# A change to a kernel

A Trainium2 kernel in Tile. Each change is traced through the code before it is run; then its result is given, and at the end why.

## The inputs

From the reference program:

~~~python
kernel_name = 'mk_conv_seq_d2_conv_nchw512_56f4fe'
~~~

The reference program's inputs, by name, type and shape:

~~~text
x: float32 [4, 512, 64, 64]
L0_conv_wq: float32 [512, 512]
L0_conv_wk: float32 [512, 512]
L0_conv_wv: float32 [512, 512]
L0_conv_dw_kernel: float32 [1536, 1, 5, 5]
L0_conv_pw_kernel: float32 [1536, 8, 1, 1]
L0_conv_proj_kernel: float32 [512, 1024, 1, 1]
L0_conv_bn_gamma: float32 [512]
L0_conv_bn_beta: float32 [512]
L0_conv_bn_mean: float32 [512]
L0_conv_bn_var: float32 [512]
L1_conv_w_branch: float32 [4, 128, 512]
L1_conv_b_branch: float32 [4, 128]
L1_conv_bn_gamma: float32 [4, 128]
L1_conv_bn_beta: float32 [4, 128]
L1_conv_w_att1: float32 [64, 512]
L1_conv_b_att1: float32 [64]
L1_conv_w_att2: float32 [512, 64]
L1_conv_b_att2: float32 [512]
L1_conv_w_fuse: float32 [512, 512]
L1_conv_b_fuse: float32 [512]
L1_conv_ln_gamma: float32 [512]
L1_conv_ln_beta: float32 [512]
~~~

## The kernel

This version passes the check below. Parts that the changes do not touch are left out, as marked.

~~~python
from contextlib import ExitStack
import concourse.bass as bass
import concourse.tile as tile
from concourse import mybir
from concourse.bass import ts
from concourse._compat import with_exitstack
F32 = mybir.dt.float32
AF = mybir.ActivationFunctionType
ALU = mybir.AluOpType
AX = mybir.AxisListType
B, C, H, W = 4, 512, 64, 64
N = H * W
P = 128
NCH = C // P
NG = 4
NJ = N // 512
WB = W + 2
KEY, VALUE, QUERY = range(3)
(V_BNG, V_BNB, V_BNM, V_BNV, V_BRB, V_BRG, V_BRBETA, V_ATT2, V_LNG, V_LNB, V_FB) = range(11)
NV = 11
ATT_EPS = 1e-15
BN0_EPS = 1e-5
BN1_SCALE = 1.0 / (1.0 + 1e-5) ** 0.5
SOBEL_EPS = 1e-8
LN_EPS = 1e-6
HB, WH = H // 2, W // 2
STRIPS = [(half, k) for half in range(2) for k in range(4)]
KV_ORDER = (1, 0, 2, 3, 4, 5, 6, 7)
Q_ORDER = (6, 7, 5, 4, 3, 2, 1, 0)
OUT_STRIPS = [(half, u, row) for half in range(2) for u in range(2) for row in range(2)]
BLOCKS = [(dx, dy) for dx in (0, -1, 1) for dy in (0, -1, 1)]
VROW = (W + 4) * 66
PATCH = 4 * 8 * 66
CONST = {}
_at = 0
for _name, _n in (("ident", P), ("bdmask", P), ("hmask", 32), ("spread", P), ("csum", P), ("jmask", 4), ("esel", 8)):
    CONST[_name] = slice(_at, _at + _n)
    _at += _n
NCONST = _at
SHARE_Y, SHARE_E, SHARE_F = 90.0, 450.0, 100.0
WAIT_Y, WAIT_E, WAIT_F = 32.0, 16.0, 26.0
FILL_Y, FILL_F = 6.9, 2.95
FILL_FIRST, FILL_ATT = 34.0, 18.0
ALONE = 10
FILL_EACH = ((NCH * NJ - ALONE) * FILL_Y + 40 * FILL_F - FILL_FIRST - FILL_ATT) / (4 * NJ // 2 - 1)
LEFT_E = 14.0
T_PROJ, T_TURN, T_SCORES, T_CONV, T_CORR, T_SMALL = 3.4, 0.5, 0.3, 9.6, 1.0, 0.9
WORK, VALS = 18, 3
def _span(d, n):
    return max(0, -d), n - max(0, d)
@with_exitstack
def conv_seq_kernel(
    ctx: ExitStack, tc, x, wqkv, dpk, wtab, proj, projc, pwk, bn0, consts, vec, watt1, batt1, watt2, wbr, wfuse, out
):
    nc = tc.nc
    const = ctx.enter_context(tc.tile_pool(name="const", bufs=1))
    small = ctx.enter_context(tc.tile_pool(name="small", bufs=2))
    psum = ctx.enter_context(tc.tile_pool(name="psum", bufs=4, space=bass.MemoryType.PSUM))
    dram = ctx.enter_context(tc.tile_pool(name="dram", bufs=2, space=bass.MemoryType.DRAM))
    front = ctx.enter_context(ExitStack())
    keep = front.enter_context(tc.tile_pool(name="keep", bufs=1))
    xst = front.enter_context(tc.tile_pool(name="xst", bufs=5))
    mini = front.enter_context(tc.tile_pool(name="mini", bufs=2))
    gw = front.enter_context(tc.tile_pool(name="gw", bufs=2))
    vals = front.enter_context(tc.tile_pool(name="vals", bufs=VALS))
    work = front.enter_context(tc.tile_pool(name="work", bufs=WORK))
    ctx.enter_context(tc.manual_schedule(engines={mybir.EngineType.PE}))
    def work_tile(name, n=512):
        return work.tile([P, 512], F32, tag="w", name=name)[:, :n]
    def ps_tile(name):
        return psum.tile([P, 512], F32, tag="ps", name=name)
    def quad_tiles(name):
        return [psum.tile([P, 512], F32, tag="quad", name=name) for _ in range(4)]
    def squares(ap):
        return ap.rearrange("p (b r x c) -> p r c x b", b=8, r=2, c=2)
    def every(ap, c):
        return ap.rearrange("p (n c) -> p c n", c=4)[:, c, :]
    def rows(ap, width=W):
        return ap.rearrange("p (r c) -> p r c", c=width)
    consts_sb = const.tile([P, NCONST], F32, name="consts_sb")
    table = {name: consts_sb[:, at] for name, at in CONST.items()}
    ident, bdmask, hmask, spread = table["ident"], table["bdmask"], table["hmask"], table["spread"]
    vec_sb = const.tile([P, NV, 4], F32, name="vec_sb")
    batt1_sb = const.tile([64, 1], F32, name="batt1_sb")
    def const_col(name, value):
        t = const.tile([P, 1], F32, name=name)
        nc.gpsimd.memset(t, value)
        return t
# ... lines 89 to 92 left out
    ones = const.tile([P, P], F32, name="ones")
    nc.gpsimd.memset(ones, 1.0)
    inps = {}
    for t in (KEY, QUERY):
        inps[t] = keep.tile([P, 4, HB + 2, WH], F32, name=f"inp{t}")
# ... lines 98 to 100 left out
    for n in range(3):
        vt = keep.tile([P, 4, 4, 33], F32, name=f"vt{n}")
        nc.gpsimd.memset(vt, 1.0)
        vts.append(vt)
    near = [dram.tile([2, H + 4, W + 4, 66], F32, name=f"near{n}", bufs=1) for n in range(2)]
    mixed = dram.tile([NG, P, C], F32, name="mixed", bufs=1)
    def near_border(v):
        zeros = vals.tile([P, PATCH], F32, name="zeros", tag="vals")
        nc.gpsimd.memset(zeros, 0.0)
        for at in (0, W + 2):
            for half in (v[0], v[1]):
                nc.sync.dma_start(
                    out=half[:, at : at + 2, :].rearrange("r x d -> r (x d)"), in_=zeros[0 : H + 4, 0:132]
                )
                nc.sync.dma_start(
                    out=half[at : at + 2, :, :].rearrange("r x d -> x r d"),
                    in_=zeros[0 : W + 4, 0:132].rearrange("p (r d) -> p r d", r=2),
                )
    inv0 = const.tile([P, 4], F32, name="inv0")
    shift0 = const.tile([P, 4], F32, name="shift0")
    inv0_row = const.tile([P, C], F32, name="inv0_row")
    scale1 = const.tile([P, 4], F32, name="scale1")
    shift1 = const.tile([P, 4], F32, name="shift1")
    fbias = const.tile([P, 4], F32, name="fbias")
# ... lines 125 to 142 left out
    def center_bias():
        fb_ps = ps_tile("fb_ps")
        nc.tensor.matmul(fb_ps[:, 0:4], lhsT=ones, rhs=vec_sb[:, V_FB, :], start=True, stop=True)
        fb_mean = const.tile([P, 1], F32, name="fb_mean")
        nc.vector.tensor_reduce(fb_mean, fb_ps[:, 0:4], AX.X, ALU.add)
        nc.vector.tensor_scalar(fb_mean, fb_mean, 1.0 / C, None, ALU.mult)
        nc.vector.tensor_scalar(fbias, vec_sb[:, V_FB, :], fb_mean, None, ALU.subtract)
    ys = [dram.tile([4, P, WB, WB], F32, name=f"y{n}", bufs=1) for n in range(2)]
    zero_row = const.tile([P, NCH, WB], F32, name="zero_row")
    nc.gpsimd.memset(zero_row, 0.0)
    def border(y):
        for r in (0, H + 1):
            nc.sync.dma_start(out=y[:, :, r, :].rearrange("c p w -> p c w"), in_=zero_row)
    xs = {}
    first = ExitStack()
    x_first = first.enter_context(tc.tile_pool(name="x_first", bufs=12, side="right"))
    class Group:
        def __init__(self, b, heads, cheads, folded, g):
            self.b, self.heads, self.cheads, self.folded, self.g = b, heads, cheads, folded, g
            self.near_dram = near[(NG * b + g) % 2]
            self.w, self.mat = {}, {}
            self.strip, self.rq, self.held, self.conv, self.near = {}, {}, {}, {}, {}
            self.nears = iter([(half, jp, b) for half in range(2) for jp in range(2) for b in range(2)])
        def load_w(self, t):
            self.w[t] = gw.tile([P, NCH, P], F32, name="w_sb", tag="w_sb", bufs=3)
            nc.sync.dma_start(out=self.w[t], in_=wqkv[self.g, t])
        def load_mat(self, t):
            dp = gw.tile([P, 4, 44], F32, name="dp_sb", tag="dp_sb", bufs=2)
            nc.sync.dma_start(out=dp, in_=dpk[self.g, t // QUERY])
            self.mat[t] = gw.tile([P, 4, 36, 8], F32, name="mat", tag="mat")
            nc.gpsimd.tensor_tensor(
                self.mat[t],
                dp[:, :, 0:36].unsqueeze(3).to_broadcast([P, 4, 36, 8]),
                dp[:, :, 36:44].unsqueeze(2).to_broadcast([P, 4, 36, 8]),
                ALU.mult,
            )
        def load_x(self, j):
            xs[self.b, j] = []
            for n in range(2):
                pool = x_first if self.b == 0 and j not in Q_ORDER[:2] else xst
                xt = pool.tile([P, 2, 512], F32, name="xt", tag="xt")
                nc.sync.dma_start(out=xt, in_=x[self.b, j, :, 2 * n : 2 * n + 2, :])
                xs[self.b, j] += [xt[:, 0, :], xt[:, 1, :]]
# ... lines 186 to 189 left out
            ps = ps_tile("proj")
# ... lines 191 to 196 left out
            s = work_tile("strip")
            nc.scalar.copy(s, ps)
            if t == QUERY:
                self.rq[j] = work_tile("rq")
# ... lines 201 to 207 left out
        def values(self, j):
            half, k = STRIPS[j]
            ps = ps_tile("val")
            for c in range(4):
                for n in range(NCH):
                    nc.tensor.matmul(
                        ps[:, ts(c, P)], lhsT=every(xs[self.b, j][n], c), rhs=self.w[VALUE][:, n, :],
                        start=(n == 0), stop=(n == NCH - 1),
                    )
            if self.b and j not in Q_ORDER[:2]:
                del xs[self.b, j]
            vt = vts[KV_ORDER.index(j) % 3]
            nc.vector.tensor_copy(
                vt.rearrange("p c q d -> p (c q) d")[:, :, 0:32], ps.rearrange("p (a d) -> p a d", d=32)
            )
            row, col = divmod(k, 2)
            for jp in range(2):
                nc.sync.dma_start(
                    out=self.near_dram[
                        jp, 2 + row + 32 * half : 2 + row + 32 * half + 32 : 2, 2 + col : 2 + col + W : 2, :
                    ].rearrange("r (x c) d -> r x c d", c=4),
                    in_=vt[:, :, 2 * jp : 2 * jp + 2, :].rearrange("p c q d -> p c (q d)"),
                )
        def turn(self, j):
            kt_ps = ps_tile("tr")
            for c in range(4):
                nc.tensor.transpose(kt_ps[:, ts(c, P)], every(self.strip[j], c), ident)
            kt = work_tile("kt")
            nc.scalar.activation(kt, kt_ps, AF.Relu)
            self.held[j] = kt, vts[KV_ORDER.index(j) % 3]
            del self.strip[j]
        def scores(self, j):
# ... lines 240 to 247 left out
            if j == KV_ORDER[0]:
                self.s = mini.tile([P, 33], F32, name="s_sb")
# ... lines 250 to 252 left out
            if j == KV_ORDER[-1]:
                self.ks = mini.tile([P, 32], F32, name="ks_sb")
                nc.vector.tensor_scalar(self.ks, hmask, self.s[:, 32:33], None, ALU.mult)
                self.sb = mini.tile([P, 4, 32], F32, name="sbd", bufs=1)
# ... lines 257 to 260 left out
        def fold_turn(self):
            t_ps = ps_tile("st")
            nc.tensor.transpose(t_ps[:, 0:P], self.sb.rearrange("p q d -> p (q d)"), ident)
            self.st = mini.tile([P, P], F32, name="stt", bufs=1)
            nc.scalar.copy(self.st, t_ps[:, 0:P])
            self.p = work_tile("p")
            nc.sync.dma_start(out=self.p, in_=proj[self.g])
        def fold(self):
            ps = ps_tile("fold")
            nc.tensor.matmul(ps, lhsT=self.st, rhs=self.p, start=True, stop=True)
            f = work_tile("f")
            nc.vector.tensor_mul(f, ps, inv0_row)
            nc.sync.dma_start(out=self.folded[0, :, self.g, :], in_=f)
        def invert(self, den):
            rec = work_tile("rec")
            nc.vector.tensor_scalar(rec, den, ATT_EPS, None, ALU.add)
            nc.vector.reciprocal(rec, rec)
            return rec
        def denominators(self, half):
            den = ps_tile("den")
            for k in range(4):
                nc.tensor.matmul(
                    den[32 * k : 32 * k + 32, :], lhsT=self.ks, rhs=self.rq[4 * half + k], start=True, stop=True
                )
            self.rec = self.invert(den)
        def spread_out(self, rec):
            banks = quad_tiles("over")
            for k in range(4):
                q = slice(32 * k, 32 * k + 32)
                nc.tensor.matmul(banks[k], lhsT=spread[q, :], rhs=rec[q, :], start=True, stop=True)
            return banks
        def divide(self, half):
            banks = self.spread_out(self.rec)
            for k in range(4):
                q = work_tile("q")
                nc.vector.tensor_mul(q, self.rq.pop(4 * half + k), banks[k])
                row, col = divmod(k, 2)
                nc.sync.dma_start(
                    out=self.heads[half, :, row, :, self.g, col, :].rearrange("u p x -> p u x"),
                    in_=q.rearrange("p (u x) -> p u x", u=2),
                )
        def convolve(self, t, half):
            banks = quad_tiles("cv")
            for n, (dx, dy) in enumerate(BLOCKS):
                c0, c1 = _span(dx, WH)
                at = 4 * (3 * (dx + 1) + dy + 1)
                r0 = 1 + 16 * half + dy
                for j in range(4):
                    for i in range(4):
                        q = slice(32 * i, 32 * i + 32)
                        nc.tensor.matmul(
                            rows(banks[i], WH)[32 * j : 32 * j + 32, :, c0:c1],
                            lhsT=self.mat[t][q, j, at : at + 4, :],
                            rhs=inps[t][q, j, r0 : r0 + 16, c0 + dx : c1 + dx],
                            start=(n == 0), stop=(n == len(BLOCKS) - 1),
                        )
            outs = []
            for i in range(4):
                o = work_tile("co")
                if t == KEY:
                    if half == 0 and i == 0:
                        self.ksum = mini.tile([P, 4, 4], F32, name="ksum")
                    for r in range(2):
                        nc.scalar.activation(
                            o.rearrange("p (r c x b) -> p r c x b", r=2, c=2, b=8)[:, r], squares(banks[i])[:, r],
                            AF.Relu, accum_out=self.ksum[:, 2 * half + r, i : i + 1],
                        )
                else:
                    nc.scalar.activation(o, banks[i], AF.Relu)
                outs.append(o)
            self.conv[t] = outs
        def conv_turn(self, half, i):
            kt_ps = ps_tile("ctr")
            for c in range(4):
                nc.tensor.transpose(kt_ps[:, ts(c, P)], self.conv[KEY][i][:, ts(c, P)], ident)
            kt = work_tile("ckt")
            nc.scalar.copy(kt, kt_ps)
            self.held["c", i] = kt
        def load_near(self, count):
            for _ in range(count):
                half, jp, b = at = next(self.nears, (None,) * 3)
                if half is not None:
                    self.near[at] = vals.tile([P, PATCH], F32, name="near", tag="vals")
                    for part in range(2):
                        v = self.near_dram[jp, 4 * (8 * half + b), 32 * part]
                        nc.sync.dma_start(
                            out=self.near[at][64 * part : 64 * part + 64, :],
                            in_=bass.AP(v.tensor, v.offset, [[4 * 66, 8], [VROW, 32], [1, 8 * 66]]),
                        )
        def correlate(self, half, jp, step):
            if step == 0:
                self.banks = [psum.tile([P, 512], F32, tag="quad", name="corr") for _ in range(2)]
            b, r = step // 2, step % 2
            v = self.near[half, jp, b].rearrange("p (r x d) -> p r x d", r=4, x=8)
            r0, r1 = (2 * r, 4) if b == 0 else (0, 2 + 2 * r)
            w0 = 4 * b + r0 - 2 * r
            for n in (2 * r, 2 * r + 1):
                c0 = 2 * (n % 2)
                for jj in range(2):
                    for i in range(4):
                        at = P * n + 32 * (2 * jp + jj)
                        nc.tensor.matmul(
                            self.banks[jj][32 * i : 32 * i + 32, 48 * w0 : 48 * (w0 + r1 - r0)],
                            lhsT=self.held["c", i][:, at : at + 32],
                            rhs=v[:, r0:r1, c0 : c0 + 6, 33 * jj + 8 * i : 33 * jj + 8 * i + 8],
                            start=(b == 0 and n == 0), stop=(b == 1 and n == 3),
                        )
            if step == 3:
                self.weigh(half, jp)
            if step % 2:
                del self.near[half, jp, b]
                self.load_near(1)
        def weigh(self, half, jp):
            if half == 0 and jp == 0:
                self.ct = mini.tile([P, 2, 4, 8], F32, name="ct", bufs=1)
            for n in range(2):
                w = work_tile("weighed", 288)
                nc.vector.tensor_mul(w, self.banks[n][:, 0:288], self.wtab[:, 2 * jp + n, :])
                nc.vector.tensor_reduce(
                    self.ct[:, half, 2 * jp + n, :], w.rearrange("p (a d) -> p d a", d=8), AX.X, ALU.add
                )
        def load_wtab(self):
            self.wtab = gw.tile([P, 4, 288], F32, name="wtab_sb", tag="wtab_sb", bufs=1)
            nc.sync.dma_start(out=self.wtab, in_=wtab[self.g])
        def load_pc(self):
            self.pc = work_tile("pc")
            if self.b:
                nc.sync.dma_start(out=self.pc, in_=mixed[self.g])
            else:
                self.rest = work_tile("projc")
                nc.sync.dma_start(out=self.rest, in_=projc[self.g])
                self.pw = mini.tile([P, 8], F32, name="pw")
                nc.sync.dma_start(out=self.pw, in_=pwk[self.g])
        def mix(self):
            if self.b:
                return
            pwb = mini.tile([P, 16, 8], F32, name="pwb", bufs=1)
            nc.vector.tensor_mul(
                pwb, bdmask.rearrange("p (h d) -> p h d", d=8), self.pw.unsqueeze(1).to_broadcast([P, 16, 8])
            )
            ps = ps_tile("mix")
            nc.tensor.matmul(ps, lhsT=pwb.rearrange("p h d -> p (h d)"), rhs=self.rest, start=True, stop=True)
            nc.scalar.copy(self.pc, ps)
            nc.sync.dma_start(out=mixed[self.g], in_=self.pc)
        def conv_sums(self):
            total = mini.tile([P, 4], F32, name="ktotal")
            nc.vector.tensor_reduce(total, self.ksum.rearrange("p a i -> p i a"), AX.X, ALU.add)
            ps = ps_tile("ksum_ps")
            nc.tensor.matmul(ps[:, 0:4], lhsT=table["csum"], rhs=total, start=True, stop=True)
            self.kc = mini.tile([P, 4, 32], F32, name="kc_sb", bufs=1)
            for i in range(4):
                nc.vector.tensor_scalar(self.kc[:, i, :], hmask, ps[:, i : i + 1], None, ALU.mult)
        def conv_weights(self):
            st = mini.tile([P, 4, 8], F32, name="cst", bufs=1)
            nc.vector.tensor_add(st, self.ct[:, 0], self.ct[:, 1])
            self.cst = mini.tile([P, 4, 4, 8], F32, name="cstw", bufs=1)
            nc.vector.tensor_mul(
                self.cst, st.unsqueeze(1).to_broadcast([P, 4, 4, 8]),
                table["jmask"].unsqueeze(2).unsqueeze(3).to_broadcast([P, 4, 4, 8]),
            )
        def conv_heads(self):
            ps = ps_tile("heads_ps")
            nc.tensor.matmul(
                ps[:, 0:8], lhsT=self.cst.rearrange("p i j d -> p (i j d)"), rhs=table["esel"], start=True, stop=True
            )
            self.csb = mini.tile([P, 16, 8], F32, name="csb", bufs=1)
            nc.vector.tensor_mul(
                self.csb, bdmask.rearrange("p (h e) -> p h e", e=8), ps[:, 0:8].unsqueeze(1).to_broadcast([P, 16, 8])
            )
        def conv_fold(self):
            ps = ps_tile("cfold")
            nc.tensor.matmul(ps, lhsT=self.csb.rearrange("p h e -> p (h e)"), rhs=self.pc, start=True, stop=True)
            self.pc = None
            f = work_tile("f")
            nc.vector.tensor_mul(f, ps, inv0_row)
            nc.sync.dma_start(out=self.folded[1, :, self.g, :], in_=f)
        def conv_denominators(self, half):
            den = ps_tile("cden")
            for i in range(4):
                nc.tensor.matmul(
                    den[32 * i : 32 * i + 32, :], lhsT=self.kc[:, i, :], rhs=self.conv[QUERY][i], start=True, stop=True
                )
            self.crec = self.invert(den)
        def conv_divide(self, half):
            banks = self.spread_out(self.crec)
            for i in range(4):
                q = work_tile("cq")
                nc.vector.tensor_mul(q, self.conv[QUERY][i], banks[i])
                nc.sync.dma_start(out=self.cheads[half, self.g, i], in_=q)
        def keys_and_values(self, before):
            def pj(t, j):
                return [(T_PROJ, lambda: self.project(KEY, KV_ORDER[j]) if t == KEY else self.values(KV_ORDER[j]))]
            def tr(j):
                return [(T_TURN, lambda: self.turn(KV_ORDER[j]))]
            def sc(j):
                return [(T_SCORES, lambda: self.scores(KV_ORDER[j]))]
            def q(method, *args):
                t = {"convolve": T_CONV, "correlate": T_CORR, "load_pc": 0.0}.get(method, T_SMALL)
                return [(t, lambda: getattr(before, method)(*args))] if before else []
            def co(jp, first):
                return q("correlate", 1, jp, first) + q("correlate", 1, jp, first + 1)
            return sum([
                pj(KEY, 0), q("conv_sums"), pj(VALUE, 0), q("divide", 0), pj(KEY, 1), pj(VALUE, 1), co(0, 0), tr(0),
                pj(KEY, 2), co(0, 2), pj(VALUE, 2), sc(0), tr(1), co(1, 0), pj(KEY, 3), co(1, 2), q("load_pc"), pj(VALUE, 3), sc(1), tr(2),
                q("convolve", QUERY, 0), pj(KEY, 4), q("mix"), q("conv_weights"), sc(2), tr(3), pj(VALUE, 4),
                q("conv_heads"), q("conv_denominators", 0), pj(KEY, 5), q("conv_fold"), q("conv_divide", 0), sc(3), tr(4),
# ... lines 467 to 470 left out
        def queries(self):
            def pj(j):
                return [(T_PROJ, lambda: self.project(QUERY, Q_ORDER[j]))]
            def cv(half):
                return [(T_CONV, lambda: self.convolve(KEY, half))]
            def ct(half, i):
                return [(T_TURN, lambda: self.conv_turn(half, i))]
            def co(jp, first):
                return [(T_CORR, lambda c=c: self.correlate(0, jp, c)) for c in (first, first + 1)]
            def own(method, *args):
                return [(T_SMALL, lambda: getattr(self, method)(*args))]
            return sum([
                pj(0), own("scores", KV_ORDER[6]), own("turn", KV_ORDER[7]), pj(1), cv(0), pj(2), own("scores", KV_ORDER[7]), ct(0, 0), ct(0, 1), pj(3),
                ct(0, 2), own("denominators", 1), ct(0, 3), own("fold_turn"), pj(4), own("divide", 1), pj(5), co(0, 0),
# ... lines 485 to 487 left out
    def project_out(b, heads, cheads, folded, side):
# ... lines 489 to 491 left out
        with ExitStack() as stack:
            pool = stack.enter_context(tc.tile_pool(name=f"Y{b}", bufs=1, side=side, reuse_waits="tile"))
            fold_sb = []
            for n in range(2):
                t = pool.tile([P, NG, C], F32, name=f"fold_sb{n}")
# ... lines 497 to 499 left out
            for n in range(2):
                t = pool.tile([P, 8, WB], F32, name=f"yt{n}")
# ... lines 502 to 504 left out
            def load(half, u, row):
                hd = []
                for g in range(2 * NG):
                    t = pool.tile([P, 512], F32, name="hd", tag="hd", bufs=11 if side == "right" else 10)
                    if g < NG:
                        nc.sync.dma_start(out=t, in_=heads[half, u, row, :, g].rearrange("p c x -> p (c x)"))
                    else:
                        for col in range(2):
                            nc.sync.dma_start(
                                out=t[:, ts(col, 256)],
                                in_=cheads[half, g - NG].rearrange("i (j m e) x -> m (i j) e x", j=4, m=4)[
                                    2 * row + col, :, :, ts(u, 256)
                                ],
                            )
                    hd.append(t)
                return hd
            def image(ap):
                return ap.rearrange("p (c r x) -> p r x c", c=2, r=8)
            for n, (half, u, row) in enumerate(OUT_STRIPS):
                hd = load(half, u, row)
                if n == 0:
                    yield WAIT_Y
                for c in range(NCH):
                    xr = pool.tile([P, 512], F32, name="xr", tag="xr", bufs=3)
                    j = 4 * half + 2 * row
                    nc.sync.dma_start(
                        out=xr.rearrange("p (c x) -> p c x", c=2),
                        in_=x[b, j : j + 2, :, c, 256 * u : 256 * u + 256].rearrange("c p x -> p c x"),
                    )
                    ps = ps_tile("yps")
                    for g in range(2 * NG):
# ... lines 536 to 538 left out
                        )
                    yt = yts[c % 2]
                    nc.vector.scalar_tensor_tensor(
                        yt[:, :, 1 : W + 1].rearrange("p r (x c) -> p r x c", c=2), image(ps),
                        shift0[:, c : c + 1], image(xr), ALU.add, ALU.add,
                    )
                    at = 1 + row + 16 * (2 * half + u)
                    nc.sync.dma_start(out=y[c, :, at : at + 15 : 2, :], in_=yt)
                    yield SHARE_Y / (NJ * NCH)
    def edge_branches(b, efs, pool_sb, side):
        y = ys[b % 2]
        with ExitStack() as stack:
            pool = stack.enter_context(tc.tile_pool(name=f"E{b}", bufs=2, side=side, reuse_waits="tile"))
            wbr_sb = pool.tile([P, 4, NCH, P], F32, name="wbr_sb", bufs=1)
# ... lines 553 to 559 left out
            def edges(u, pair):
                win = pool.tile([P, 2, (tall + 2) * WB], F32, name="win", tag="win")
# ... lines 562 to 568 left out
                maps = pool.tile([P, 4, 2, tall * WB], F32, name="maps", tag="maps", bufs=3)
                flat = maps.rearrange("p k c x -> p (k c x)")
                lap, sobel, grad = (maps[:, n, :, 0:run] for n in (0, 2, 3))
                dv = pool.tile([P, 2, 2, tall * WB], F32, name="dv", tag="dv", bufs=1)
# ... lines 573 to 579 left out
                nc.vector.tensor_add(lap, mid[:, :, 0:run], mid[:, :, 2 : run + 2])
                nc.vector.scalar_tensor_tensor(lap, mid[:, :, 1 : run + 1], -6.0, lap, ALU.mult, ALU.add)
                nc.vector.tensor_add(lap, lap, smooth[:, :, 1 : run + 1])
                lap2 = pool.tile([P, 2, run], F32, name="lap2", tag="lap2", bufs=1)
                nc.scalar.activation(lap2, lap, AF.Square)
                first, second = (
                    maps[:, n : n + 2].rearrange("p k c x -> p (k c) x")[:, :, 0:run] for n in (0, 2)
                )
# ... lines 588 to 596 left out
            def product(ps, k, c, maps):
                nc.tensor.matmul(
                    rows(ps), lhsT=wbr_sb[:, k, c, :], rhs=rows(maps[:, slot[k], c % 2, :], WB)[:, :, 0:W],
                    start=(c == 0), stop=(c == NCH - 1),
                )
            def store(u, ks, parts):
                o = pool.tile([P, 2, wide], F32, name="ef_o", tag="ef_o")
                for n, k in enumerate(ks):
                    nc.scalar.activation(
                        o[:, n, :], parts[n], AF.Gelu,
                        bias=shift1[:, k : k + 1], scale=scale1[:, k : k + 1], accum_out=pool_sb[:, k, u : u + 1],
                    )
                at, step = wide * u % 512, ks[1] - ks[0]
                nc.scalar.dma_start(out=efs[wide * u // 512][:, ks[0] : ks[1] + 1 : step, at : at + wide], in_=o)
            def branches(u, ks, maps):
                bank = ps_tile("br")
                parts = [bank[:, 0:wide], bank[:, wide : 2 * wide]]
                for n, k in enumerate(ks):
                    for c in range(NCH):
                        product(parts[n], k, c, maps[c // 2])
                store(u, ks, parts)
# ... lines 618 to 647 left out
    def fuse_out(b, efs, pool_sb, side):
        y = ys[b % 2]
        with ExitStack() as stack:
            pool = stack.enter_context(tc.tile_pool(name=f"F{b}", bufs=2, side=side, reuse_waits="tile"))
            wf_sb = pool.tile([P, NCH, C], F32, name="wf_sb", bufs=1)
            nc.sync.dma_start(out=wf_sb, in_=wfuse)
            watt1_sb = pool.tile([P, NCH, 64], F32, name="watt1_sb", tag="sq", bufs=3)
            nc.sync.dma_start(out=watt1_sb, in_=watt1)
            watt2_sb = pool.tile([64, C], F32, name="watt2_sb", tag="sq", bufs=3)
            nc.sync.dma_start(out=watt2_sb, in_=watt2)
            wf_mean = small.tile([P, NCH], F32, name="wf_mean")
            nc.vector.tensor_reduce(wf_mean, wf_sb, AX.X, ALU.add)
            nc.vector.tensor_scalar(wf_mean, wf_mean, 1.0 / C, None, ALU.mult)
            yield 0.0
            pooled = small.tile([P, 4], F32, name="pooled")
# ... lines 663 to 671 left out
            hid = small.tile([64, 1], F32, name="hid")
# ... lines 673 to 677 left out
            att = small.tile([P, 4], F32, name="att")
# ... lines 679 to 684 left out
            yield 8.0
            share = SHARE_F / (NJ * 5)
            late = b >= B - 2
            pieces = [(j, 0, 512) for j in range(NJ)]
            if b == B - 1:
                pieces[-1:] = [(NJ - 1, 0, 256), (NJ - 1, 256, 512)]
            def fuse(c, ef, zs, total, n):
                ps = ps_tile("zps")[:, :n]
                for k in range(4):
                    nc.tensor.matmul(ps, lhsT=wf_sb[:, k, ts(c, P)], rhs=ef[k], start=(k == 0), stop=(k == 3))
                sq = total if c == 0 else pool.tile([P, 512], F32, name="sq", tag="sq", bufs=3)[:, :n]
                nc.scalar.activation(sq, ps, AF.Square, bias=fbias[:, c : c + 1])
                z = pool.tile([P, 512], F32, name="z", tag="z", bufs=8 if late else 6)[:, :n]
                if b == B - 2:
# ... lines 699 to 704 left out
            def norm(piece, zs, total):
# ... lines 706 to 709 left out
                rstd = pool.tile([P, 512], F32, name="rstd", tag="rstd", bufs=1)[:, :n]
# ... lines 711 to 713 left out
                for c in range(NCH):
                    z = zs[c]
                    yr = pool.tile([P, 8 * WB], F32, name="yr", tag="yr")[:, : high * WB]
# ... lines 717 to 726 left out
            for piece in pieces + [None]:
                if piece:
                    j, first, end = piece
                    n = end - first
                    ef = []
                    for k in range(4):
                        t = pool.tile([P, 512], F32, name="ef", tag="ef", bufs=8)[:, :n]
                        nc.sync.dma_start(out=t, in_=efs[j][:, k, first:end])
                        ef.append(t)
                    zs = []
                    total = pool.tile([P, 512], F32, name="total", tag="total")[:, :n]
# ... lines 738 to 754 left out
    def stages(b, heads, cheads, folded, side="right"):
        efs = [dram.tile([P, 4, 512], F32, name=f"ef{j}") for j in range(NJ)]
        pool_sb = small.tile([P, 4, 2 * NJ if side == "right" else NJ], F32, name="pool_sb")
        return [
            project_out(b, heads, cheads, folded, side), edge_branches(b, efs, pool_sb, side),
            fuse_out(b, efs, pool_sb, side),
        ]
    groups = []
    for b in range(B):
        heads = dram.tile([2, 2, 2, P, NG, 2, 256], F32, name="heads")
        cheads = dram.tile([2, NG, 4, P, 512], F32, name="cheads")
        folded = dram.tile([2, P, NG, C], F32, name="folded")
        groups += [Group(b, heads, cheads, folded, g) for g in range(NG)]
    behind, due = [], [0.0]
    def advance(share):
        due[0] += share
        while behind and due[0] > 0:
            step = next(behind[0], None)
            if step is None:
                behind.pop(0)
            else:
                due[0] -= step
        if not behind:
            due[0] = 0.0
    def run(steps):
        for t, step in steps:
            step()
            advance(t * pace)
# ... lines 783 to 811 left out
    for method, args in (
        ("load_pc", ()), ("conv_sums", ()), *(("correlate", (1, 0, c)) for c in range(4)), ("divide", (0,)),
        *(("correlate", (1, 1, c)) for c in range(4)), ("convolve", (QUERY, 0)), ("mix", ()), ("conv_weights", ()),
        ("conv_denominators", (0,)), ("conv_heads", ()), ("conv_fold", ()), ("conv_divide", (0,)),
        ("convolve", (QUERY, 1)), ("conv_denominators", (1,)), ("conv_divide", (1,)),
# ... lines 817 to 832 left out
    def fill(much):
        nonlocal spent, given
        given += much
        while rest and spent < given:
            spent += FILL_Y if rest[0] is projected else FILL_F
            if next(rest[0], None) is None:
                if rest.pop(0) is projected:
                    next(fused)
# ... lines 841 to 846 left out
    for _ in range(3):
# ... lines 848 to 850 left out
        for _ in stage:
            pass
def kernel(**inputs):
# ... lines 854 to 858 left out
    wqkv = np.concatenate([a["L0_conv_wq"], a["L0_conv_wk"], a["L0_conv_wv"]], axis=0)
    wqkv = wqkv[order]
    wqkv = wqkv.reshape(NG, 3, P, NCH, P).transpose(0, 1, 4, 3, 2)
    dw = a["L0_conv_dw_kernel"].reshape(3 * C, 5, 5)[order].reshape(NG, 3, 4, 4, 8, 5, 5)
    dwk = np.zeros((NG, 3, 4, 8, 2, 2, 4, 3, 3, 2, 2), dw.dtype)
    for at in np.ndindex(2, 2, 3, 3, 2, 2):
        row, col, dx, dy, m_row, m_col = at
# ... lines 866 to 870 left out
    pwk = pw.transpose(0, 1, 3, 5, 2, 4)[:, [KEY, QUERY]]
    pwk = np.broadcast_to(pwk[:, :, :, :, None], (NG, 2, 4, 8, 4, 4, 8))
    pwk = pwk.reshape(NG, 2, P, 4, 8)
    dpk = np.concatenate([dwk, pwk], axis=4)
    wtab = np.zeros((NG, 4, 2, 2, 8, 4, 6, 6, 8), dw.dtype)
# ... lines 876 to 879 left out
    wtab = wtab.reshape(NG, P, 4, 288)
    pwv = pw[:, VALUE].transpose(0, 2, 1, 3, 4).reshape(NG, P, 8)
    proj = a["L0_conv_proj_kernel"].reshape(C, 2 * NG, P).transpose(1, 2, 0)
    projc = proj[NG:].reshape(NG, 4, 4, 8, C).transpose(0, 2, 1, 3, 4).reshape(NG, P, C)
    bn0 = np.stack([a["L0_conv_bn_gamma"], a["L0_conv_bn_var"]])
    bn0 = np.broadcast_to(bn0[:, None], (2, P, C))
# ... lines 886 to 903 left out
    vec = np.stack([a[n].reshape(4, P) for n in names]).transpose(2, 0, 1)
    arrays = {
        "x": a["x"].reshape(B, NCH, P, 2, 16, 2, WH, 2).transpose(0, 3, 5, 7, 2, 1, 4, 6).reshape(B, NJ, P, NCH, 512),
        "wqkv": wqkv,
        "dpk": dpk,
        "wtab": wtab,
        "proj": proj[:NG],
        "projc": projc,
# ... lines 912 to 923 left out
    for name, v in arrays.items():
        v = np.ascontiguousarray(v)
        sent[f"in_{name}"] = v
        args.append(nc.dram_tensor(f"in_{name}", v.shape, mybir.dt.from_np(v.dtype), kind="ExternalInput").ap())
    args.append(nc.dram_tensor("out_0", (B, NCH, P, N), F32, kind="ExternalOutput").ap())
# ... lines 929 to 933 left out
~~~

## The check

Each version is built for the chip and then run in the instruction-level simulator with its race detector on. The run must end, and the outputs must be finite and agree with the reference within bounds. A version can fail by a data race, a semaphore race, a deadlock, NaN or inf, wrong values, a read of memory that it has not written, or a refusal by the build. The simulator fills memory that was never written with NaN and refuses most reads of bytes that still belong to an earlier tile. Tile gives a tile its slot at its first write; tiles of one tag take their slots in the order in which the code first writes them, while other ready work may be reordered; a deadlock over slots is found when the kernel is built.

## Change 1, to the kernel above

~~~diff
--- before.py
+++ after.py
@@ -29,8 +29,8 @@
 Q_ORDER = (6, 7, 5, 4, 3, 2, 1, 0)
 OUT_STRIPS = [(half, u, row) for half in range(2) for u in range(2) for row in range(2)]
 BLOCKS = [(dx, dy) for dx in (0, -1, 1) for dy in (0, -1, 1)]
-VROW = (W + 4) * 66
-PATCH = 4 * 8 * 66
+PIX = 4 * 33
+PATCH = 4 * 8 * PIX
 CONST = {}
 _at = 0
 for _name, _n in (("ident", P), ("bdmask", P), ("hmask", 32), ("spread", P), ("csum", P), ("jmask", 4), ("esel", 8)):
@@ -45,12 +45,12 @@
 FILL_EACH = ((NCH * NJ - ALONE) * FILL_Y + 40 * FILL_F - FILL_FIRST - FILL_ATT) / (4 * NJ // 2 - 1)
 LEFT_E = 14.0
 T_PROJ, T_TURN, T_SCORES, T_CONV, T_CORR, T_SMALL = 3.4, 0.5, 0.3, 9.6, 1.0, 0.9
-WORK, VALS = 18, 3
+WORK, VALS = 16, 2
 def _span(d, n):
     return max(0, -d), n - max(0, d)
 @with_exitstack
 def conv_seq_kernel(
-    ctx: ExitStack, tc, x, wqkv, dpk, wtab, proj, projc, pwk, bn0, consts, vec, watt1, batt1, watt2, wbr, wfuse, out
+    ctx: ExitStack, tc, x, xrow, wqkv, dpk, wtab, proj, projc, pwk, bn0, consts, vec, watt1, batt1, watt2, wbr, wfuse, out
 ):
     nc = tc.nc
     const = ctx.enter_context(tc.tile_pool(name="const", bufs=1))
@@ -73,8 +73,6 @@
         return [psum.tile([P, 512], F32, tag="quad", name=name) for _ in range(4)]
     def squares(ap):
         return ap.rearrange("p (b r x c) -> p r c x b", b=8, r=2, c=2)
-    def every(ap, c):
-        return ap.rearrange("p (n c) -> p c n", c=4)[:, c, :]
     def rows(ap, width=W):
         return ap.rearrange("p (r c) -> p r c", c=width)
     consts_sb = const.tile([P, NCONST], F32, name="consts_sb")
@@ -102,19 +100,15 @@
         vt = keep.tile([P, 4, 4, 33], F32, name=f"vt{n}")
         nc.gpsimd.memset(vt, 1.0)
         vts.append(vt)
-    near = [dram.tile([2, H + 4, W + 4, 66], F32, name=f"near{n}", bufs=1) for n in range(2)]
+    near = [dram.tile([H + 4, W + 4, PIX], F32, name=f"near{n}", bufs=1) for n in range(2)]
     mixed = dram.tile([NG, P, C], F32, name="mixed", bufs=1)
     def near_border(v):
         zeros = vals.tile([P, PATCH], F32, name="zeros", tag="vals")
         nc.gpsimd.memset(zeros, 0.0)
         for at in (0, W + 2):
-            for half in (v[0], v[1]):
+            for ap in (v[:, at : at + 2, :], v[at : at + 2, :, :].rearrange("r x d -> x r d")):
                 nc.sync.dma_start(
-                    out=half[:, at : at + 2, :].rearrange("r x d -> r (x d)"), in_=zeros[0 : H + 4, 0:132]
-                )
-                nc.sync.dma_start(
-                    out=half[at : at + 2, :, :].rearrange("r x d -> x r d"),
-                    in_=zeros[0 : W + 4, 0:132].rearrange("p (r d) -> p r d", r=2),
+                    out=ap, in_=zeros[0 : H + 4, 0 : 2 * PIX].rearrange("p (n d) -> p n d", n=2)
                 )
     inv0 = const.tile([P, 4], F32, name="inv0")
     shift0 = const.tile([P, 4], F32, name="shift0")
@@ -161,8 +155,8 @@
             self.b, self.heads, self.cheads, self.folded, self.g = b, heads, cheads, folded, g
             self.near_dram = near[(NG * b + g) % 2]
             self.w, self.mat = {}, {}
-            self.strip, self.rq, self.held, self.conv, self.near = {}, {}, {}, {}, {}
-            self.nears = iter([(half, jp, b) for half in range(2) for jp in range(2) for b in range(2)])
+            self.strip, self.rq, self.held, self.conv, self.near, self.banks = {}, {}, {}, {}, {}, {}
+            self.nears = iter([(half, b) for half in range(2) for b in range(2)])
         def load_w(self, t):
             self.w[t] = gw.tile([P, NCH, P], F32, name="w_sb", tag="w_sb", bufs=3)
             nc.sync.dma_start(out=self.w[t], in_=wqkv[self.g, t])
@@ -211,7 +205,7 @@
             for c in range(4):
                 for n in range(NCH):
                     nc.tensor.matmul(
-                        ps[:, ts(c, P)], lhsT=every(xs[self.b, j][n], c), rhs=self.w[VALUE][:, n, :],
+                        ps[:, ts(c, P)], lhsT=xs[self.b, j][n][:, ts(c, P)], rhs=self.w[VALUE][:, n, :],
                         start=(n == 0), stop=(n == NCH - 1),
                     )
             if self.b and j not in Q_ORDER[:2]:
@@ -221,17 +215,16 @@
                 vt.rearrange("p c q d -> p (c q) d")[:, :, 0:32], ps.rearrange("p (a d) -> p a d", d=32)
             )
             row, col = divmod(k, 2)
-            for jp in range(2):
+            for y in range(4):
+                at = 2 + row + 2 * y + 32 * half
                 nc.sync.dma_start(
-                    out=self.near_dram[
-                        jp, 2 + row + 32 * half : 2 + row + 32 * half + 32 : 2, 2 + col : 2 + col + W : 2, :
-                    ].rearrange("r (x c) d -> r x c d", c=4),
-                    in_=vt[:, :, 2 * jp : 2 * jp + 2, :].rearrange("p c q d -> p c (q d)"),
+                    out=self.near_dram[at : at + 25 : 8, 2 + col : 2 + col + W : 2, :].rearrange("c x d -> x c d"),
+                    in_=vt[32 * y : 32 * y + 32].rearrange("p c q d -> p c (q d)"),
                 )
         def turn(self, j):
             kt_ps = ps_tile("tr")
             for c in range(4):
-                nc.tensor.transpose(kt_ps[:, ts(c, P)], every(self.strip[j], c), ident)
+                nc.tensor.transpose(kt_ps[:, ts(c, P)], self.strip[j][:, ts(c, P)], ident)
             kt = work_tile("kt")
             nc.scalar.activation(kt, kt_ps, AF.Relu)
             self.held[j] = kt, vts[KV_ORDER.index(j) % 3]
@@ -338,20 +331,20 @@
             self.held["c", i] = kt
         def load_near(self, count):
             for _ in range(count):
-                half, jp, b = at = next(self.nears, (None,) * 3)
+                half, b = at = next(self.nears, (None,) * 2)
                 if half is not None:
                     self.near[at] = vals.tile([P, PATCH], F32, name="near", tag="vals")
                     for part in range(2):
-                        v = self.near_dram[jp, 4 * (8 * half + b), 32 * part]
+                        v = self.near_dram[4 * (8 * half + b), 32 * part]
                         nc.sync.dma_start(
                             out=self.near[at][64 * part : 64 * part + 64, :],
-                            in_=bass.AP(v.tensor, v.offset, [[4 * 66, 8], [VROW, 32], [1, 8 * 66]]),
+                            in_=bass.AP(v.tensor, v.offset, [[4 * PIX, 8], [(W + 4) * PIX, 32], [1, 8 * PIX]]),
                         )
-        def correlate(self, half, jp, step):
-            if step == 0:
-                self.banks = [psum.tile([P, 512], F32, tag="quad", name="corr") for _ in range(2)]
-            b, r = step // 2, step % 2
-            v = self.near[half, jp, b].rearrange("p (r x d) -> p r x d", r=4, x=8)
+        def correlate(self, half, b, step):
+            jp, r = divmod(step, 2)
+            if b == 0 and r == 0:
+                self.banks[jp] = [psum.tile([P, 512], F32, tag="quad", name="corr") for _ in range(2)]
+            v = self.near[half, b].rearrange("p (r x d) -> p r x d", r=4, x=8)
             r0, r1 = (2 * r, 4) if b == 0 else (0, 2 + 2 * r)
             w0 = 4 * b + r0 - 2 * r
             for n in (2 * r, 2 * r + 1):
@@ -360,22 +353,22 @@
                     for i in range(4):
                         at = P * n + 32 * (2 * jp + jj)
                         nc.tensor.matmul(
-                            self.banks[jj][32 * i : 32 * i + 32, 48 * w0 : 48 * (w0 + r1 - r0)],
+                            self.banks[jp][jj][32 * i : 32 * i + 32, 48 * w0 : 48 * (w0 + r1 - r0)],
                             lhsT=self.held["c", i][:, at : at + 32],
-                            rhs=v[:, r0:r1, c0 : c0 + 6, 33 * jj + 8 * i : 33 * jj + 8 * i + 8],
+                            rhs=v[:, r0:r1, c0 : c0 + 6, 33 * (2 * jp + jj) + 8 * i : 33 * (2 * jp + jj) + 8 * i + 8],
                             start=(b == 0 and n == 0), stop=(b == 1 and n == 3),
                         )
+            if b == 1 and r == 1:
+                self.weigh(half, jp)
             if step == 3:
-                self.weigh(half, jp)
-            if step % 2:
-                del self.near[half, jp, b]
+                del self.near[half, b]
                 self.load_near(1)
         def weigh(self, half, jp):
             if half == 0 and jp == 0:
                 self.ct = mini.tile([P, 2, 4, 8], F32, name="ct", bufs=1)
             for n in range(2):
                 w = work_tile("weighed", 288)
-                nc.vector.tensor_mul(w, self.banks[n][:, 0:288], self.wtab[:, 2 * jp + n, :])
+                nc.vector.tensor_mul(w, self.banks[jp][n][:, 0:288], self.wtab[:, 2 * jp + n, :])
                 nc.vector.tensor_reduce(
                     self.ct[:, half, 2 * jp + n, :], w.rearrange("p (a d) -> p d a", d=8), AX.X, ALU.add
                 )
@@ -457,8 +450,8 @@
             def q(method, *args):
                 t = {"convolve": T_CONV, "correlate": T_CORR, "load_pc": 0.0}.get(method, T_SMALL)
                 return [(t, lambda: getattr(before, method)(*args))] if before else []
-            def co(jp, first):
-                return q("correlate", 1, jp, first) + q("correlate", 1, jp, first + 1)
+            def co(b, first):
+                return q("correlate", 1, b, first) + q("correlate", 1, b, first + 1)
             return sum([
                 pj(KEY, 0), q("conv_sums"), pj(VALUE, 0), q("divide", 0), pj(KEY, 1), pj(VALUE, 1), co(0, 0), tr(0),
                 pj(KEY, 2), co(0, 2), pj(VALUE, 2), sc(0), tr(1), co(1, 0), pj(KEY, 3), co(1, 2), q("load_pc"), pj(VALUE, 3), sc(1), tr(2),
@@ -475,8 +468,8 @@
                 return [(T_CONV, lambda: self.convolve(KEY, half))]
             def ct(half, i):
                 return [(T_TURN, lambda: self.conv_turn(half, i))]
-            def co(jp, first):
-                return [(T_CORR, lambda c=c: self.correlate(0, jp, c)) for c in (first, first + 1)]
+            def co(b, first):
+                return [(T_CORR, lambda c=c: self.correlate(0, b, c)) for c in (first, first + 1)]
             def own(method, *args):
                 return [(T_SMALL, lambda: getattr(self, method)(*args))]
             return sum([
@@ -518,19 +511,13 @@
                             )
                     hd.append(t)
                 return hd
-            def image(ap):
-                return ap.rearrange("p (c r x) -> p r x c", c=2, r=8)
             for n, (half, u, row) in enumerate(OUT_STRIPS):
                 hd = load(half, u, row)
                 if n == 0:
                     yield WAIT_Y
                 for c in range(NCH):
                     xr = pool.tile([P, 512], F32, name="xr", tag="xr", bufs=3)
-                    j = 4 * half + 2 * row
-                    nc.sync.dma_start(
-                        out=xr.rearrange("p (c x) -> p c x", c=2),
-                        in_=x[b, j : j + 2, :, c, 256 * u : 256 * u + 256].rearrange("c p x -> p c x"),
-                    )
+                    nc.sync.dma_start(out=xr, in_=xrow[b, n, :, c, :])
                     ps = ps_tile("yps")
                     for g in range(2 * NG):
                         nc.tensor.matmul(
@@ -539,8 +526,9 @@
                         )
                     yt = yts[c % 2]
                     nc.vector.scalar_tensor_tensor(
-                        yt[:, :, 1 : W + 1].rearrange("p r (x c) -> p r x c", c=2), image(ps),
-                        shift0[:, c : c + 1], image(xr), ALU.add, ALU.add,
+                        yt[:, :, 1 : W + 1].rearrange("p r (x c) -> p r x c", c=2),
+                        ps.rearrange("p (c r x) -> p r x c", c=2, r=8), shift0[:, c : c + 1],
+                        xr.rearrange("p (r x c) -> p r x c", c=2, r=8), ALU.add, ALU.add,
                     )
                     at = 1 + row + 16 * (2 * half + u)
                     nc.sync.dma_start(out=y[c, :, at : at + 15 : 2, :], in_=yt)
@@ -730,7 +718,7 @@
                     n = end - first
                     ef = []
                     for k in range(4):
-                        t = pool.tile([P, 512], F32, name="ef", tag="ef", bufs=8)[:, :n]
+                        t = pool.tile([P, 512], F32, name="ef", tag="ef", bufs=8 if late else 7)[:, :n]
                         nc.sync.dma_start(out=t, in_=efs[j][:, k, first:end])
                         ef.append(t)
                     zs = []
@@ -904,6 +892,7 @@
     vec = np.stack([a[n].reshape(4, P) for n in names]).transpose(2, 0, 1)
     arrays = {
         "x": a["x"].reshape(B, NCH, P, 2, 16, 2, WH, 2).transpose(0, 3, 5, 7, 2, 1, 4, 6).reshape(B, NJ, P, NCH, 512),
+        "xrow": a["x"].reshape(B, NCH, P, 4, 8, 2, W).transpose(0, 3, 5, 2, 1, 4, 6).reshape(B, NJ, P, NCH, 512),
         "wqkv": wqkv,
         "dpk": dpk,
         "wtab": wtab,
~~~

### Trace

1. The diff in order.
   - Constants: `PIX = 4*33 = 132`; `PATCH` 2112 → 4224 floats; `WORK` 18 → 16; `VALS` 3 → 2.
   - Signature gains `xrow`; `every` is removed.
   - `near` becomes two DRAM tiles `[68, 68, 132]`; `near_border` has two DMAs per `at`.
   - `Group.__init__`: `banks` is a dict, `nears` has four `(half, b)` entries.
   - `values`: contiguous lhsT slices and four stores by `y`. `turn`: contiguous slices.
   - `load_near`: a patch holds all four 33-wide blocks of a pixel.
   - `correlate(half, b, step)`: `jp` comes from the step, with two `quad` tiles per `jp`. `weigh` reads `banks[jp]`. The `co` helpers pass `b`.
   - `project_out`: `xr` comes from `xrow` and the views change. `ef`: bufs 7 unless late. `arrays` gains `xrow`.

2. Does the new pixel order in `values` match its store? A strip of `x` is (16 rows, 32 columns), pixel 32r + x. Slice c holds 128c + p, so partition p = 32y + x and row r = 4c + y. The image row is 2r + row = 8c + 2y + row. The store starts at `at = 2 + row + 2*y + 32*half` and takes `at : at + 25 : 8`, which is four rows, one per c.
   - First trip (j with half 0, k 0, y 0): rows 2, 10, 18, 26.
   - Middle trip (y 2): rows 6, 14, 22, 30.
   - Last (half 1, row 1, y 3): at = 41, rows 41, 49, 57, 65, inside 68.
   Columns `2 + col` with step 2 give 32. Both sides are [32, 4, 132], and the SBUF partition comes from dim 0. It matches.

3. `turn` transposes `strip[:, ts(c, P)]`, so its pixels sit on the same partitions as in `vt` slice c. The printed holder pairs `kt` with that `vt`. The body of `scores` is left out; a sum over pixels is indifferent to a common order.

4. Border: `v[:, at:at+2, :]` is [68, 2, 132], and the other view, [2, 68, 132] rearranged, is [68, 2, 132]. The source is `zeros[0:68, 0:264]` split in two, written by the memset. Bands 0–1 and 66–67 are covered on both axes; inner rows and columns 2–65 are written by `values`. The caller of `near_border` is left out.

5. `load_near`: the source is 8 · 32 · 1056 = 270336 elements and the destination 64 · 4224 = 270336. Rows begin at 4(8·half + b), the last at 36, and end at 67. Columns begin at 32·part + 4·7 = 60 at most and end at 67. Partition 8x + b' gets four rows by eight pixels, as `correlate` views with r=4, x=8 and d = 132. Head offset `33 * (2 * jp + jj) + 8 * i + 8` reaches 99 + 32 = 131, inside 132. The access is in bounds.

6. `xrow` axes after the transpose are B, (half, u), row, P, NCH, 8, W. Flattened index 4·half + 2u + row is exactly n in `OUT_STRIPS`. The free order (r, x, c) matches `xr.rearrange("p (r x c) -> p r x c")`; the PSUM side keeps (c, r, x). The vector instruction has one PSUM tensor input and one SBUF tensor input, which is legal. The argument order follows the dict, x then xrow, like the signature.

7. Space: `vals` goes from 3·2112·4 = 25344 to 2·4224·4 = 33792 bytes, +8448; `work` loses 4096; non-late `ef` loses 2048. The net is +4352 or +2304 per partition. The full total cannot be formed with pools partly left out.

8. Accumulation flags: for each `jp` and `jj` the bank's first matmul on each quadrant is b=0, n=0 with start, covering columns 0:192. Later ones have start false until b=1, n=3. The Trainium skill's PSUM page says a matmul without `first_mm` adds where the bit is set and overwrites where it is clear. Each bank holds one group per quadrant, so no other start clears its bits while it is open.

9. How long do the `quad` slots stay held? The pool has `bufs=4`, so `quad` has four slots and `ps` four: eight 2 KiB banks, all of PSUM. In the old code `correlate(half, jp, 0..3)` took two tiles and ended in `weigh`. Now `correlate(half, 0, 0)` takes two tiles for jp 0 and `correlate(half, 0, 2)` two more for jp 1. jp 0 is weighed at (b 1, step 1), jp 1 at (b 1, step 3). So from (b 0, step 2) to (b 1, step 1) all four slots are held.

10. Does another `quad` user fall in that window? The printed users are `spread_out` (in `divide` and `conv_divide`) and `convolve`, each taking four.
   - `keys_and_values`: `q("divide", 0)` precedes `co(0, 0)`. Up to `co(1, 2)` come only `tr`, `pj` and `sc`; `turn` and `values` use `ps_tile`, as does the printed head of `project`. `convolve` follows `co(1, 2)`. No `quad` user is printed inside the window.
   - `queries`: `divide` 1 comes before `co(0, 0)`; the rest is left out.
   - The last group's list, not touched by the diff: `correlate (1, 0, c)` for c 0..3, then `("divide", (0,))`, then `correlate (1, 1, c)`. Here `divide` lies inside the window.

11. Running that list by hand: (1,0,0) takes slots 0 and 1; (1,0,1) adds to them; (1,0,2) takes 2 and 3; (1,0,3) adds to them, and the condition `b == 1 and r == 1` is false, so nothing is weighed. `divide(0)` calls `quad_tiles("over")`, whose first matmul `banks[k]`, k = 0, needs a fifth slot. Slots 0 and 1 are released only after `weigh(1, 0)`, which reads the results of (1,1,0) and (1,1,1). Those matmuls come later in the code.

12. Could the scheduler issue (1,1,*) ahead of `divide`? The line `tc.manual_schedule(engines={mybir.EngineType.PE})` puts TensorE under a manual schedule, and the step list is its written order. Tiles of one tag are also first written in code order, but the (1,1,*) matmuls are not first writes, so the PE order is what closes the cycle: the `over` matmul waits for a slot, the slot for `weigh`, `weigh` for matmuls behind the `over` matmul. Under the old meaning of the second argument, (1,0,0..3) finished jp 0 and the same `divide` was harmless.

13. Remaining place: `VALS = 2` against the initial `load_near` count, which is left out. A third early load could only wait for `correlate` to finish with a patch; no finding rests on it.

14. Weighing: layouts, bounds and flags hold. The cycle over the four `quad` slots in the last group's list is independent of data and timing, and is met when the kernel is scheduled. A lack of SBUF space is only possible. The forecast is a deadlock found by the build.

Verdict before the run: it deadlocks (chance of passing: 4 in 100).

### Result

The version deadlocked.

~~~text
DeadlockException: Deadlock detected!
Tile over_34094 (needed by I-34098, InstMatmult from kernel.py::283) is waiting for a slot of tag 'quad' of pool 'psum' (bufs=4); all of that tag's slots are held by corr_33993, corr_33994, corr_34040, corr_34041.
Tile win_34499 (needed by I-34500, InstDMACopy from kernel.py::550) is waiting for a slot of tag 'win' (without tag= or offset=, a tile's tag is its name) of pool 'E2' (bufs=2); all of that tag's slots are held by win_34392, win_34412.
Tile maps_34394 (needed by I-34400, InstTensorTensor from kernel.py::568) is waiting for a slot of tag 'maps' (without tag= or offset=, a tile's tag is its name) of pool 'E2' (bufs=3); all of that tag's slots are held by maps_33937, maps_34060, maps_34116.
Tile dv_34415 (needed by I-34416, InstTensorTensor from kernel.py::563) is waiting for a slot of tag 'dv' (without tag= or offset=, a tile's tag is its name) of pool 'E2' (bufs=1); all of that tag's slots are held by dv_34395.
If the tiles on a line above must be live at the same time, raise bufs= for their tag or give some of them another tag.
  line 918, in kernel: with tile.TileContext(nc) as tc:
~~~

## Trying a fix

Steps 9 to 12 found this: over_34094, the InstMatmult from kernel.py::283, waits for one of four quad slots, all held by corr_33993, corr_33994, corr_34040 and corr_34041. The repair must keep ("divide", (0,)) outside the eight correlations, as keys_and_values does by placing it first.

~~~diff
--- before.py
+++ after.py
@@ -799,5 +799,5 @@
     last = groups[-1]
     for method, args in (
-        ("load_pc", ()), ("conv_sums", ()), *(("correlate", (1, 0, c)) for c in range(4)), ("divide", (0,)),
+        ("load_pc", ()), ("conv_sums", ()), ("divide", (0,)), *(("correlate", (1, 0, c)) for c in range(4)),
         *(("correlate", (1, 1, c)) for c in range(4)), ("convolve", (QUERY, 0)), ("mix", ()), ("conv_weights", ()),
         ("conv_denominators", (0,)), ("conv_heads", ()), ("conv_fold", ()), ("conv_divide", (0,)),
~~~

The four over tiles are now taken and read before any corr tile of half 1 exists, and the eight correlations run through both weigh calls with no other quad user between them. The waits for win, maps and dv in E2 are likely consequences of the stopped order. A work-slot shortage with WORK at 16 remains possible, though pc, rec, four held, four rq and four q tiles make 14. A fault hidden in left-out lines also remains possible; passing is likelier. Chance of passing: 84 in 100.

The patched version passed the check.

The run confirms the cause and the fit of `WORK` at 16; the patched version was not run on a chip. The patch cures the fault and keeps the whole change, giving up only the later place of `divide`. "The repair must keep" it outside all eight correlations is too strong: after `(1, 0, 1)` or `(1, 1, 1)` two slots are free, and each `over` tile is released by its own `tensor_mul`. The waits on `win`, `maps` and `dv` in `E2` went away with the same patch.

## Why change 1 failed

The deciding rule comes from the check's text and `manual_schedule`: a tile waits for a slot of its tag, and TensorE keeps the written order, so a first write by TensorE may not wait for a release that needs TensorE work written behind it.

Before the change the second argument was `jp`. The first four correlations filled one pair of banks, and their last step weighed it, so `divide` in the same place found no pair left open.

On a chip. The build stops while the instructions are being ordered, so no program exists and nothing reaches a chip.

The trace in hindsight. The forecast was right, and steps 9 to 12 decided it. Step 3 rested on the left-out body of `scores`, step 4 on the unseen caller of `near_border`, step 10 partly on the left-out rest of `queries`, and step 13 on the unseen initial `load_near` count. The patched version differs from the failing one in a single printed line, so its pass settles those doubts as far as the check tests them. It also settles the space question of step 7: the pools fit.

To carry over. When a change makes accumulators stay open across more steps, count the tag's held slots through every step list that calls it, including lists the diff does not touch, and look for another user of that tag inside the longer window.
